# A change to a kernel

A Trainium2 kernel in Tile. Each change is traced through the code before it is run; then its result is given, and at the end why.

## The inputs

From the reference program:

~~~python
kernel_name = 'mk_gnn_preln_d1_gnn_r8_e85c33'
_drawn_inputs = setup_inputs
def setup_inputs(seed: int=0):
    np.random.seed(seed)
    _w = jnp.asarray
    def _rec_inputs():
        import jax
        import jax.numpy as jnp
        _gk = jax.random.key(seed)
        x = -6.415e-05 + 1 * jax.random.normal(jax.random.fold_in(_gk, 1), (1250, 1024), jnp.float32)
        src = jax.random.randint(jax.random.fold_in(_gk, 2), (20000,), 0, 1250, jnp.int32)
        dst = jax.random.randint(jax.random.fold_in(_gk, 3), (20000,), 0, 1250, jnp.int32)
        _o = jnp.argsort(dst, stable=True)
        src = src[_o]
        dst = dst[_o]
        edge_type_8 = jax.random.randint(jax.random.fold_in(_gk, 12), (20000,), 0, 8, jnp.int32)
        return (x, src, dst, edge_type_8)
    x, src, dst, edge_type_8 = _rec_inputs()
    def _L0_gnn_setup():
        import jax, jax.numpy as jnp
        import numpy as np
        N, D, R, E = (1250, 1024, 8, 10000)
        def _rgcn(x, edge_index, edge_type, weight, root, bias):
            src, dst = (edge_index[0], edge_index[1])
            msgs = x[src]
            out = x @ root + bias
            n = x.shape[0]
            for r in range(weight.shape[0]):
                mask = (edge_type == r).astype(x.dtype)
                sums = jax.ops.segment_sum(msgs * mask[:, None], dst, num_segments=n)
                cnt = jax.ops.segment_sum(mask, dst, num_segments=n)
                mean = sums / jnp.maximum(cnt, 1.0)[:, None]
                out = out + mean @ weight[r]
            return out
        key = jax.random.key(seed)
        ks = jax.random.split(key, 8)
        s = 1.0 / np.sqrt(D)
        x = jax.random.normal(ks[0], (N, D), dtype=jnp.float32)
        edge_index = jax.random.randint(ks[1], (2, E), 0, N, dtype=jnp.int64)
        edge_type = jax.random.randint(ks[2], (E,), 0, R, dtype=jnp.int64)
        weight = jax.random.normal(ks[3], (R, D, D), dtype=jnp.float32) * s
        root = jax.random.normal(ks[4], (D, D), dtype=jnp.float32) * s
        bias = jnp.zeros((D,), dtype=jnp.float32)
        w_gate = jax.random.normal(ks[5], (2 * D, D), dtype=jnp.float32) * (1.0 / np.sqrt(2 * D))
        b_gate = jnp.zeros((D,), dtype=jnp.float32)
        return {'x': x, 'edge_index': edge_index, 'edge_type': edge_type, 'weight': weight, 'root': root, 'bias': bias, 'w_gate': w_gate, 'b_gate': b_gate}
    _L0_gnn_all = _L0_gnn_setup()
    _L0_gnn_in = {k: v for k, v in _L0_gnn_all.items() if k in ('weight', 'root', 'bias', 'w_gate', 'b_gate')}
    del _L0_gnn_all
    return {'x': x, 'src': src, 'dst': dst, 'edge_type_8': edge_type_8, 'L0_gnn_weight': _L0_gnn_in['weight'], 'L0_gnn_root': _L0_gnn_in['root'], 'L0_gnn_bias': _L0_gnn_in['bias'], 'L0_gnn_w_gate': _L0_gnn_in['w_gate'], 'L0_gnn_b_gate': _L0_gnn_in['b_gate']}
def setup_inputs(seed=0):
    import zlib
    import numpy as np
    out = dict(_drawn_inputs(seed))
    spreads = {'L0_gnn_bias': (0.0, 0.1), 'L0_gnn_b_gate': (0.0, 0.1)}
    factors = {}
    for name, (base, spread) in spreads.items():
        noise = np.random.default_rng([zlib.crc32(name.encode()), seed]).standard_normal(out[name].shape)
        drawn = base * np.exp(spread * noise) if base else spread * noise
        out[name] = jnp.asarray(drawn.astype(out[name].dtype))
    for name, factor in factors.items():
        out[name] = (out[name] * factor).astype(out[name].dtype)
    return out
~~~

## The kernel

This version passes the check below. Parts that the changes do not touch are left out, as marked.

~~~python
from contextlib import ExitStack
from itertools import zip_longest
import concourse.bass as bass
import concourse.tile as tile
from concourse import mybir
from concourse.masks import make_identity
from concourse._compat import with_exitstack
F32 = mybir.dt.float32
BF16 = mybir.dt.bfloat16
I32 = mybir.dt.int32
AF = mybir.ActivationFunctionType
OP = mybir.AluOpType
# ... lines 13 to 28 left out
):
# ... lines 30 to 33 left out
    P = 128
# ... lines 35 to 38 left out
    KQ = KC // 2
    Q = D // 2
    H = Q // 2
    ND = -(-N // P)
    NP = ND // 2
    NCH = -(-E // P)
# ... lines 45 to 61 left out
    A11, A12, A22, S1, S2, S3, S4 = range(7)
# ... lines 63 to 66 left out
    def block(d):
        return slice(d * P, d * P + nrows(d))
    def nedges(c):
        return P if c < NCH - 1 else EL
    const = ctx.enter_context(tc.tile_pool(name="const", bufs=1))
    keep = ctx.enter_context(tc.tile_pool(name="keep", bufs=1))
    wpool = ctx.enter_context(tc.tile_pool(name="wpool", bufs=1))
    rows = ctx.enter_context(tc.tile_pool(name="rows", bufs=4))
    dram = ctx.enter_context(tc.tile_pool(name="dram", bufs=1, space=bass.MemoryType.DRAM))
    psum = ctx.enter_context(tc.tile_pool(name="psum", bufs=1, space=bass.MemoryType.PSUM))
    h_dram = dram.tile([N, D], F32, name="h_dram")
    u_dram = [dram.tile([N, D], F32, name=f"u_dram{g}") for g in range(G - 1)]
    hr_dram = dram.tile([N, D], F32, name="hr_dram")
    z_dram = dram.tile([N, D], F32, name="z_dram")
    xh_dram = dram.tile([N, D], F32, name="xh_dram")
    last_dram = dram.tile([N, D], F32, name="last_dram")
    keys_dram = dram.tile([NCH * P], I32, name="keys_dram")
    los_dram = dram.tile([NCH * P], I32, name="los_dram")
    y = [dram.tile([(R0[g + 1] - R0[g]) * N, D], F32, name=f"y{g}") for g in range(G)]
    table = dram.tile([G * KEYS * WIDE, 1], I32, name="table")
    table_more = dram.tile([G * KEYS * MORE, 1], I32, name="table_more")
    edges_dram = dram.tile([3, P, NCH], F32, name="edges_dram")
# ... lines 89 to 95 stand in the diff
            self.w, self.old = w, old
        def load(self, i, j, to, queue=None, k=slice(0, KQ)):
            queue = queue or (nc.scalar if self.old else nc.sync)
            queue.dma_start(to[:, k], self.w[i * Q + k.start * P:i * Q + k.stop * P,
                                             j * Q:(j + 1) * Q]
                            .rearrange("(k p) n -> p k n", p=P))
            return to
        def load_first(self, k=slice(0, KQ)):
            old = self.old
            if old is None:
                free = wbuf
                self.place = dict(b11=free[0], t3=free[1], b22=free[2], t1=free[3], t2=free[4],
                                  b21=free[5], t4=free[6])
                self.spare = free[7:]
            else:
                p = old.place
                self.place = dict(b11=old.spare[0], t3=old.spare[1], b22=p["b11"], t1=p["t1"],
                                  t2=p["t2"], b21=p["b22"], t4=p["t3"])
                self.spare = [p["b21"], p["t4"]]
            p = self.place
            self.of = {A11: p["b11"], A12: p["b21"], S4: p["b22"], S1: p["t1"], S2: p["t2"],
                       S3: p["t3"], A22: p["t4"]}
            self.load(0, 0, p["b11"], k=k)
        def load_next(self):
            self.load(0, 1, self.place["t3"], nc.sync)
        def load_b22(self):
            self.load(1, 1, self.place["b22"])
        def load_b21(self):
            self.load(1, 0, self.place["b21"])
        def make_t1(self, k=slice(0, KQ)):
            p = self.place
            nc.vector.tensor_sub(p["t1"][:, k], p["t3"][:, k], p["b11"][:, k])
        def make_t2(self, k=slice(0, KQ)):
            p = self.place
            nc.vector.tensor_sub(p["t2"][:, k], p["b22"][:, k], p["t1"][:, k])
        def make_t3(self):
            p = self.place
            nc.vector.tensor_sub(p["t3"], p["b22"], p["t3"])
        def make_t4(self):
            p = self.place
            nc.vector.tensor_sub(p["t4"], p["b21"], p["t2"])
    class Second:
        def __init__(self, f, i):
            b = f.place["b21"]
            f0, f1 = [t.rearrange("p k n -> p (k n)") for t in f.spare]
            self.b11, self.b12, self.b21, self.b22 = [
                b[:, k:k + 2, c:c + H] for k in (0, 2) for c in (0, H)]
            self.t1, self.t2, self.t3, self.t4 = [
                f0[:, k * Q:(k + 1) * Q].rearrange("p (k n) -> p k n", k=2) for k in range(4)]
            self.s1, self.s2, self.s3, self.s4 = [
                f1[:, k * H:(k + 1) * H].rearrange("p (k n) -> p k n", k=2) for k in range(4)]
            self.p1_p6, self.p5, self.p7 = f1[:, 2 * Q:3 * Q], f1[:, 3 * Q:3 * Q + H], \
                f1[:, 3 * Q + H:]
            self.a11, self.a12, self.a21, self.a22 = [
                h_op[i + o][:, A12, k:k + 2] for o in (0, 1) for k in (0, 2)]
        def right(self, k):
            to, a, b = ((self.t1, self.b12, self.b11), (self.t2, self.b22, self.t1),
                        (self.t3, self.b22, self.b12), (self.t4, self.b21, self.t2))[k]
            nc.vector.tensor_sub(to, a, b)
        def left(self):
            nc.vector.tensor_add(self.s1, self.a21, self.a22)
            nc.vector.tensor_sub(self.s2, self.s1, self.a11)
            nc.vector.tensor_sub(self.s3, self.a11, self.a21)
            nc.vector.tensor_sub(self.s4, self.a12, self.s2)
        def add(self, p, a, b, fresh=False):
            for k in range(2):
                nc.tensor.matmul(p, a[:, k, :], b[:, k, :], start=(fresh and k == 0),
                                 stop=(k == 1), skip_group_check=True)
        def first(self):
            self.b, self.c = [bank()[:, :H] for _ in range(2)]
            self.add(self.b, self.a11, self.b11, True)
            nc.scalar.copy(self.p1_p6[:, :H], self.b)
            self.add(self.c, self.s1, self.t1, True)
            nc.scalar.copy(self.p5, self.c)
        def sixth(self):
            self.add(self.b, self.s2, self.t2)
            nc.scalar.copy(self.p1_p6[:, H:], self.b)
            self.add(self.c, self.s4, self.b22)
        def seventh(self):
            self.add(self.b, self.s3, self.t3)
            nc.scalar.copy(self.p7, self.b)
        def fourth(self):
            self.add(self.b, self.a22, self.t4)
        def second(self):
            self.a = bank()[:, :H]
            self.add(self.a, self.a12, self.b21, True)
        def to_first(self, to):
            nc.vector.tensor_add(to[:, :Q], to[:, :Q], self.p1_p6)
            nc.vector.tensor_add(to[:, H:Q], to[:, H:Q], self.c)
        def second_to_first(self, to):
            nc.vector.tensor_add(to[:, :H], to[:, :H], self.a)
        def to_second(self, to):
            nc.vector.tensor_add(to[:, H:Q], to[:, H:Q], self.p5)
            nc.vector.tensor_add(to[:, H:Q], to[:, H:Q], self.p7)
        def fourth_to_second(self, to):
            nc.vector.tensor_add(to[:, :H], to[:, :H], self.b)
    class Third:
        def __init__(self, f, i, room):
            b = f.place["b22"]
            self.b11, self.b12, self.b21, self.b22 = [
                b[:, k:k + 2, c:c + H] for k in (0, 2) for c in (0, H)]
            self.a11, self.a12, self.a21, self.a22 = [
                h_op[i + o][:, S4, k:k + 2] for o in (0, 1) for k in (0, 2)]
            self.t1, self.t2, self.s1, self.s2 = room
        def sums(self):
            nc.vector.tensor_add(self.s1, self.a21, self.a22)
            nc.vector.tensor_sub(self.t1, self.b12, self.b11)
            nc.vector.tensor_sub(self.s2, self.s1, self.a11)
            nc.vector.tensor_sub(self.t2, self.b22, self.t1)
        def next_sums(self):
            nc.vector.tensor_sub(self.s1, self.a11, self.a21)
            nc.vector.tensor_sub(self.t1, self.b22, self.b12)
            nc.vector.tensor_sub(self.s2, self.a12, self.s2)
            nc.vector.tensor_sub(self.t2, self.b21, self.t2)
        def hold(self):
            self.c0 = psum.tile([P, CG, P], F32, name="ps_n", bufs=1).rearrange("p c k -> p (c k)")
            return self.c0
        def second(self, c):
            Second.add(self, c[:, :H], self.a12, self.b21)
        def first(self):
            self.b = psum.tile([P, 512], F32, name="ps_q", bufs=1)[:, :H]
            self.c = bank()[:, :H]
            self.p = rows.tile([P, Q], F32, name="part", bufs=2)
            Second.add(self, self.b, self.a11, self.b11, True)
            nc.scalar.copy(self.p[:, :H], self.b)
            Second.add(self, self.c, self.s1, self.t1, True)
            Second.add(self, self.b, self.s2, self.t2)
            nc.scalar.copy(self.p[:, H:], self.b)
        def last(self, c):
            Second.add(self, self.b, self.s1, self.t1)
            Second.add(self, self.c0[:, H:], self.s2, self.b22)
            Second.add(self, c[:, :H], self.a22, self.t2)
        def first_to(self, to):
            nc.vector.tensor_add(to, to, self.p)
            nc.vector.tensor_add(to[:, H:], to[:, H:], self.c)
        def fifth_to(self, to):
            nc.vector.tensor_add(to[:, H:], to[:, H:], self.c)
        def last_to(self, to, to1, c):
            nc.vector.tensor_add(to, to, self.c0)
            nc.vector.tensor_add(to1, to1, c)
# ... lines 236 to 241 stand in the diff
            for i in range(KQ):
                k = KQ * half + i
                nc.tensor.transpose(p[:, i, :n], of[:n, k * P:(k + 1) * P], ident[:n, :n])
            to_n, p_n = aop[:, to, :, :n], p[:, :, :n]
            if half and relu:
                nc.vector.tensor_scalar_max(to_n, p_n, 0.0)
            elif half:
                nc.vector.tensor_copy(to_n, p_n)
            else:
                nc.scalar.activation(to_n, p_n, AF.Relu if relu else AF.Copy)
            if n < P:
                nc.gpsimd.memset(aop[:, to, :, n:], 0.0)
    def left(aop, parts=range(4)):
        for k in parts:
            to, add, a, b = ((S1, True, A21, A22), (S2, False, S1, A11), (S4, False, A12, S2),
                             (S3, False, A11, A21))[k]
# ... lines 258 to 264 stand in the diff
        def add(b, i, fresh=False, at=slice(0, Q)):
            for k in range(KQ):
                nc.tensor.matmul(b[:, at], aop[:, i, k, :], w.of[i][:, k, at],
                                 start=(fresh and k == 0), stop=(k == KQ - 1),
                                 skip_group_check=True)
        def done():
            between(step[0])
            step[0] += 1
        def filled(name):
            if fill and name in fill and fill[name]():
                done()
        def p3():
            add(c, S4)
            if third:
                third(c)
            else:
                nc.vector.tensor_add(c12, c12, c)
            done()
            filled("third")
        def p7():
            d = rows.tile([P, Q], F32, name="part", bufs=2)
            add(b, S3)
            nc.scalar.copy(d, b)
            nc.vector.tensor_add(c22, c22, d)
            done()
            filled("seventh")
            return d
        def p2():
            a = bank()
# ... lines 294 to 312 stand in the diff
        filled("sixth")
        if whole and not third:
            p3()
            d = p7()
# ... lines 317 to 331 stand in the diff
                last(b, 0)
            else:
                nc.scalar.copy(c21, b)
        else:
            for j in reversed(range(pieces)):
                at = slice(j * Q // pieces, (j + 1) * Q // pieces)
                b = bank()
                add(b, A22, True, at)
                last(b[:, at], at.start, d[:, at])
        done()
        filled("fourth")
    mats = [weight[r] for r in range(R)] + [root, w_gate[D:, :], w_gate[:D, :]]
    ROOT = R
    NM = len(mats)
    fac = []
    for w in mats:
        fac.append(Factors(w, fac[-1] if fac else None))
    def paired(s, i):
# ... lines 350 to 356 stand in the diff
            t = [h_op[k][:, S2:S3 + 1].rearrange("p a k f -> p (a k f)") for k in (2, 3)]
        else:
            t = [rows.tile([P, D], F32, name="row") for _ in range(2)]
        if two and i == 2:
            t.reverse()
        if two and i % 2 == 0:
            waiting[i] = Second(fac[s], i), t[0]
        def put(i, part, t):
            d = i + part * NP
            n = nrows(d)
            at = slice(d * P, d * P + n)
            if s >= ROOT:
                to = (hr_dram, z_dram)[s - ROOT][at, :]
            else:
                g = max(k for k in range(G) if R0[k] <= s)
                o = (s - R0[g]) * N + d * P
# ... lines 373 to 390 stand in the diff
                new.load_first()
            if (s, i, j) == (0, 0, 3) or (s > 0 and (i, j) == (3, 2)):
                new.load_next()
            if i == NP - 1:
                if j == 0:
                    new.load_b22()
                elif j == 1:
                    new.make_t1()
                elif j == 3:
                    new.load_b21()
                elif j == 4:
                    new.make_t2()
                elif j == 5:
                    new.make_t3()
            between(j)
        def sums(j):
            e = waiting[0][0]
            for k in range(4) if s > EARLY and j == 0 else (j,) if s <= EARLY and j < 4 else ():
# ... lines 409 to 414 stand in the diff
            e, to = waiting[i - i % 2]
            if thirds(s):
                if i % 2 == 0:
                    waiting_third[i] = Third(fac[s], i, room)
                q = waiting_third[i - i % 2]
                q.holds = i % 2 == 0
                def then(c):
                    if q.holds:
                        q.second(c)
# ... lines 424 to 453 stand in the diff
    steps = iter([(s, i) for s in range(NM - 1) for i in range(NP)])
    ident = const.tile([P, P], F32, name="ident")
    make_identity(nc, ident)
    for _ in range(IDLE):
        nc.tensor.matmul(bank()[:, :P], ident, ident, start=True, stop=True)
    eps = const.tile([P, 1], F32, name="eps")
    nc.gpsimd.memset(eps, EPS)
    node = const.tile([P, G, ND], I32, name="node")
    node_key = const.tile([P, G, ND], I32, name="node_key")
    idx = const.tile([P, G, ND, WIDE], I32, name="idx")
    rcp = idx.bitcast(F32)[:, :, :, SLOTS:]
    w_of = const.tile([P, G, ND, SLOTS], F32, name="w_of")
    most = const.tile([P, 2], F32, name="most")
    ids = const.tile([P, ND], I32, name="ids")
    pos_i = const.tile([P, G, ND], I32, name="pos_i")
    n_pass = const.tile([1, 1], I32, name="n_pass")
    apart = const.tile([P, 1], F32, name="apart")
    h_op = [keep.tile([P, 7, KQ, P], F32, name=f"h_op{i}") for i in range(NP)]
    def rows_of(to, of, at, op=OP.bypass):
        nc.gpsimd.indirect_dma_start(
            out=to, out_offset=None, in_=of,
            in_offset=bass.IndirectOffsetOnAxis(ap=at, axis=0), compute_op=op)
# ... lines 476 to 496 left out
        nc.vector.scalar_tensor_tensor(w, at, float(FAR), w, op0=OP.is_lt, op1=OP.mult)
# ... lines 498 to 519 left out
    with ExitStack() as early:
        ix1 = early.enter_context(tc.tile_pool(name="ix1", bufs=1))
        first_part = early.enter_context(ExitStack())
        xpool = first_part.enter_context(tc.tile_pool(name="xpool", bufs=3))
        def load_x(i, part, t=None, pieces=1):
            d = i + part * NP
            n = nrows(d)
            if t is None:
# ... lines 528 to 532 left out
        def scratch(i, part):
            return h_op[i][:, 2 * part:2 * part + 2].rearrange("p a k f -> p (a k f)")
        class Normed:
            def __init__(self, d, xt, ht):
                self.d, self.n, self.xt, self.ht = d, nrows(d), xt, ht
                self.st = xpool.tile([P, 2, 6], F32, name="st")
                self.mv, self.sd, self.rs, self.less = [
                    xpool.tile([P, w], F32, name=name)
                    for name, w in (("mv", 2), ("sd", 1), ("rs", 1), ("less", 1))]
# ... lines 542 to 569 left out
            def with_x(self, to=None):
                n = self.n
                to = self.xt if to is None else to
# ... lines 573 to 585 left out
        def factored(i, blocks):
            for part in range(2):
                transposed(h_op[i], part, blocks[part].ht, blocks[part].n)
        warm = xpool.tile([P, 1], F32, name="warm")
        x0 = [load_x(0, 0, pieces=2)]
        fac[0].load_first(slice(0, 2))
        x0.append(load_x(0, 1, pieces=2))
        nc.scalar.activation(warm, eps, AF.Sqrt)
        fac[0].load(0, 0, fac[0].place["b11"], k=slice(2, KQ))
        fac[0].load_b21()
        fac[0].load_next()
        fac[0].load_b22()
        x1 = [load_x(1, part, scratch(NP - 2, part)) for part in range(2)]
        x2 = [load_x(2, 0, h_op[2][:, S1:S2 + 1].rearrange("p a k f -> p (a k f)")), load_x(2, 1)]
        ix0 = first_part.enter_context(tc.tile_pool(name="ix0", bufs=1))
# ... lines 601 to 604 left out
        for name, of, pad in (("dst", dst, G * KEYS), ("typ", etype, R), ("src", src, 0)):
# ... lines 606 to 614 left out
        b0 = [Normed(part * NP, x0[part], scratch(NP - 1, part)) for part in range(2)]
        for b in b0:
            b.stats(0)
            b.stats(1)
            if b is b0[0]:
                b.spread()
                b.centre(2)
        transposed(h_op[0], 0, b0[0].ht, b0[0].n, True)
# ... lines 623 to 625 left out
        def second_block():
            transposed(h_op[0], 1, b0[1].ht, b0[1].n)
            fac[0].make_t1(slice(0, 2))
            left(h_op[0], (0,))
            fac[0].make_t1(slice(2, KQ))
            left(h_op[0], (1,))
            fac[0].make_t2(slice(0, 2))
            fac[0].make_t2(slice(2, KQ))
            left(h_op[0], (2, 3))
            fac[0].make_t3()
# ... lines 636 to 638 left out
        b1 = [Normed(1 + part * NP, x1[part], scratch(NP - 1 - part, 2)) for part in range(2)]
# ... lines 640 to 645 left out
        first = ix1.tile([P, NCH], F32, name="first")
# ... lines 647 to 649 left out
        before = ix1.tile([P, P], F32, name="before")
        runs = ix1.tile([P, NHI + NTB], F32, name="runs")
        def columns():
# ... lines 653 to 658 left out
            late = ix0.tile([P, 2, P], F32, name="late")
            nc.vector.tensor_single_scalar(late, f["typ"], float(R0[1]), op=OP.is_ge)
            for g in range(2, G):
                nc.vector.scalar_tensor_tensor(late, f["typ"], float(R0[g]), late,
                                               op0=OP.is_ge, op1=OP.add)
            key = ix0.tile([P, 2, P], F32, name="key")
            nc.vector.scalar_tensor_tensor(key, late, float(KEYS), f["dst"],
# ... lines 666 to 681 left out
            for g in range(1, G):
                less = late
# ... lines 684 to 692 left out
            for of, to in ((key, key_col), (row, row_col), (tb, tb_col)):
                p = bank()
# ... lines 695 to 705 left out
            nc.vector.tensor_single_scalar(first, key_col, float(WIDE), op=OP.mult)
# ... lines 707 to 713 left out
        def slots(ix):
            now = {}
            seen = {-1: ix.tile([P, CG, NHI + NTB], F32, name="seen", bufs=3)}
# ... lines 717 to 720 left out
            def one_hots(j):
# ... lines 722 to 729 left out
                is_at = ix.tile([P, CG, NHI + NTB], BF16, name="is_at", bufs=4)
# ... lines 731 to 737 left out
            def count(j):
                cs, o = chunks(j), now[j]
                m = len(cs)
                p = psum.tile([P, CG, P], F32, name="ps_n", bufs=1)[:, :, :NHI + NTB]
# ... lines 742 to 744 left out
                seen[j] = ix.tile([P, CG, NHI + NTB], F32, name="seen", bufs=3)
# ... lines 746 to 750 left out
            def load_keys(j):
                c0, m = j * CG, len(chunks(j))
                for name, of in (("k_bc", keys_dram), ("l_bc", los_dram)):
                    t = now[j][name] = ix.tile([P, CG, P], I32, name=name, bufs=3)
                    nc.sync.dma_start(t[:, :m, :].rearrange("p c e -> p (c e)"),
                                      of[None, c0 * P:(c0 + m) * P].to_broadcast([P, m * P]))
            def as_int(j):
                m = len(chunks(j))
                s_i = now[j]["s_i"] = ix.tile([P, CG, NHI], I32, name="s_i")
                nc.scalar.copy(s_i[:, 0, :], seen[j - 1][:, CG - 1, :NHI])
                if m > 1:
                    nc.scalar.copy(s_i[:, 1:m, :], seen[j][:, :m - 1, :NHI])
# ... lines 763 to 768 left out
            def as_bf16(j):
                m, o = len(chunks(j)), now[j]
                s_b = o["s_b"] = ix.tile([P, CG, 2, NHI], BF16, name="s_b")
                nc.scalar.copy(s_b[:, :m], o["s_2"][:, :m])
# ... lines 773 to 778 left out
            def place(j):
# ... lines 780 to 782 left out
                p = psum.tile([P, 512], F32, name="ps_q", bufs=1)
# ... lines 784 to 788 left out
                own = ix.tile([P, CG, 2, NHI], F32, name="own", bufs=1)
# ... lines 790 to 795 left out
                for i, c in enumerate(cs):
                    junk = ix.tile([P, P], F32, name="junk", bufs=1)
# ... lines 798 to 804 left out
                at = ix.tile([P, CG], F32, name="at")
                nc.vector.tensor_add(at[:, :m], first[:, c0:c1], rank[:, c0:c1])
# ... lines 807 to 818 left out
            for j in range(ng + 3):
                for f, of in ((as_bf16, j - 3), (one_hots, j), (load_keys, j - 1), (as_int, j - 2),
                              (None, None), (count, j - 1), (split, j - 2), (place, j - 3),
                              (to_los, j - 2), (None, None)):
                    if f is None:
# ... lines 824 to 826 left out
        def order():
            with tc.tile_pool(name="sort", bufs=1) as sp:
# ... lines 829 to 873 left out
        def norms():
# ... lines 875 to 877 left out
            fac[0].make_t4()
# ... lines 879 to 883 left out
            left(h_op[1])
# ... lines 885 to 889 left out
            b2 = [Normed(2 + part * NP, x2[part], scratch(NP - 1, part)) for part in range(2)]
# ... lines 891 to 901 left out
            left(h_op[2])
# ... lines 903 to 905 left out
            b3 = [Normed(3 + part * NP, x3[part], scratch(NP - 1, part)) for part in range(2)]
# ... lines 907 to 912 left out
            left(h_op[3])
# ... lines 914 to 918 left out
            for part in range(2):
                ht = xpool.tile([P, D], F32, name="xt") if part else scratch(NP - 1, 1)
                b = Normed(4 + part * NP, x4[part], ht)
# ... lines 922 to 929 left out
                transposed(h_op[4], part, b.ht, b.n)
                b.with_x()
                yield
            left(h_op[4])
            first_part.close()
        def index():
            for _ in zip_longest(norms(), columns()):
                yield
            with tc.tile_pool(name="ix", bufs=2) as ix:
                yield from slots(ix)
            for k, t in enumerate((key_col, row_col.bitcast(F32), rank)):
                nc.sync.dma_start(edges_dram[k], t)
            yield from order()
        todo = index()
        going = [True]
        while going[0]:
            s, i = next(steps)
            def on(j):
                if s > 0 and (i, j) in ((0, 0), (NP - 1, 5)):
                    return
                if going[0]:
                    going[0] = next(todo, 0) is None
            step(s, i, on, second_block if (s, i) == (0, 0) else None)
    with ExitStack() as edges_part:
        gpool = edges_part.enter_context(tc.tile_pool(name="gpool", bufs=GOT))
        upool = edges_part.enter_context(tc.tile_pool(name="upool", bufs=UB))
        small = edges_part.enter_context(tc.tile_pool(name="small", bufs=1))
        drc = small.tile([P, ND], F32, name="drc")
# ... lines 958 to 963 stand in the diff
            if fresh[0]:
                nc.gpsimd.memset(t, 0.0)
                fresh[0] -= 1
            return t
        def weights(g):
            t_w = got()[:, :ND * SLOTS].rearrange("p (d k) -> p d k", k=SLOTS)
            slot_weights(g, idx[:, g, :, :SLOTS], w_of[:, g], t_w, drc)
        def add_slot(u, g, d, k, at, w):
            n = nrows(d)
            t = got()
            nc.gpsimd.indirect_dma_start(
                out=t[:n], out_offset=None, in_=y[g][:, :],
                in_offset=bass.IndirectOffsetOnAxis(ap=at[:n, d, k:k + 1], axis=0),
                bounds_check=y[g].shape[0] - 1, oob_is_err=False)
            w = w[:n, d, k:k + 1]
            nc.vector.scalar_tensor_tensor(u[:n], t[:n], w, u[:n], op0=OP.mult, op1=OP.add)
        us = {}
        def new_u(d):
            return upool.tile([P, D], F32, name="u")
        def first_u(g, d):
            n = nrows(d)
# ... lines 985 to 990 left out
        def edges(g, blocks, to, late=0, more={}):
            nb = len(blocks)
            starts = [late + sum(K[g][d] for d in blocks[:b]) for b in range(nb + 1)]
# ... lines 994 to 996 left out
            u, then = {}, {}
            for t in range(-1, leaves[-1] + 4):
# ... lines 999 to 1002 left out
                for b, d in enumerate(blocks):
                    if t == leaves[b]:
                        then[t + 3] = to(d, u[d])
                if then.get(t):
                    then[t]()
# ... lines 1008 to 1014 left out
            def to(d, u):
                n = nrows(d)
                to_rows(u_dram[g][:, :], u[:n], node[:n, g, d:d + 1], f"u{g}")
            return to
        def spread(e, total, parts):
            said = [0, 0]
            def between(j):
                said[0] += 1
                while said[1] < min(total, -(-total * said[0] // parts)):
                    next(e, None)
                    said[1] += 1
                if said[0] == parts:
                    for _ in e:
                        pass
            return between
        def passes_needed():
            far_k = got()[:, :NHI]
            nc.vector.memset(far_k, 0.0)
            for g in range(G):
                for d in range(ND):
                    if K[g][d] < SLOTS:
                        nc.vector.reduce_max(far_k[:, g * ND + d:g * ND + d + 1],
# ... lines 1037 to 1042 stand in the diff
            nc.tensor.transpose(p[:1, P:2 * P], most[:, 1:2], ident)
            top = const.tile([1, 2], F32, name="top")
            nc.vector.reduce_max(top, p[:1, :2 * P].rearrange("o (a b) -> o a b", a=2), axis=AX.X)
            nc.vector.tensor_scalar(top[:, 0:1], top[:, 0:1], float(MORE - 1 - SLOTS), 0.0,
                                    op0=OP.add, op1=OP.max)
            nc.vector.tensor_single_scalar(top[:, 1:2], top[:, 1:2], 0.0, op=OP.is_gt)
            top_i = const.tile([1, 2], I32, name="top_i")
            nc.vector.tensor_copy(top_i, top)
            nc.vector.tensor_single_scalar(top_i[:, 0:1], top_i[:, 0:1], 2,
                                           op=OP.arith_shift_right)
            nc.vector.tensor_max(n_pass, top_i[:, 0:1], top_i[:, 1:2])
        def beside(e, total, s, i, last):
            between = spread(e, total, 7 * ((last - s) * NP + NP - i))
            while s <= last:
                step(s, i, between)
                s, i = next(steps, (NM, 0))
            return s, i
        s, i = next(steps)
        while s <= EARLY:
            step(s, i)
            s, i = next(steps)
        def beside_group():
# ... lines 1065 to 1075 left out
        while s < R0[1]:
# ... lines 1077 to 1087 left out
        with tc.If(passes > 0):
# ... lines 1089 to 1108 left out
            key_col, row_col, done = [edges_of[:, k * NCH:(k + 1) * NCH] for k in range(3)]
            for k, t in enumerate((key_col, row_col, done)):
                nc.gpsimd.dma_start(t, edges_dram[k])
            row_col = row_col.bitcast(I32)
            nc.vector.tensor_single_scalar(done, done, float(-SLOTS), op=OP.add)
# ... lines 1114 to 1119 left out
            with tc.For_i(0, passes, 1):
                nc.gpsimd.dma_start(table_more.rearrange("(p f) o -> p (f o)", p=P), far_more)
                nc.vector.tensor_single_scalar(under, done, 0.0, op=OP.is_lt)
                nc.vector.tensor_single_scalar(where, done, float(MORE), op=OP.is_ge)
                nc.vector.tensor_add(under, under, where)
                nc.vector.scalar_tensor_tensor(where, key_col, float(MORE), done,
# ... lines 1126 to 1141 left out
                nc.vector.tensor_single_scalar(done, done, float(-MORE), op=OP.add)
# ... lines 1143 to 1153 left out
        def place_of(what, i, part):
            o = ("z", "d").index(what)
            if i % 2:
                w = fac[NM - 1].spare[o].rearrange("p k n -> p (k n)")
                return w[:, part * D:(part + 1) * D]
            return h_op[2 + o][:, 2 * part:2 * part + 2].rearrange("p a k f -> p (a k f)")
# ... lines 1160 to 1162 left out
        def scatter_outs():
            while outs:
# ... lines 1165 to 1167 left out
        PIECES = ((2, Q), (4, H), (4, 0))
# ... lines 1169 to 1182 left out
        def gate_rows(i, j):
            if j == 2 and i + 1 < NP:
# ... lines 1185 to 1198 left out
        def gate_u(i, j):
# ... lines 1200 to 1204 left out
            elif j == 3:
                for part, d, n in pair(i):
                    transposed(h_op[i % 2], part, us.pop(d), n)
                left(h_op[i % 2])
# ... lines 1209 to 1212 left out
        def gate_load(i, j):
# ... lines 1214 to 1218 left out
            elif j == 2:
                while adds:
# ... lines 1221 to 1233 left out
        between = spread(last, LATE + sum(K[LG]) + GOT + 4, 7 * ((NM - 2 - s) * NP + NP - i))
        while s < NM - 1:
            def beside_h(j):
                between(j)
                if (s, i, j) == (NM - 2, NP - 1, 4):
                    gate_bias(0)
                if (s, i) == (NM - 2, NP - 1):
                    gate_u(0, j)
            step(s, i, beside_h)
            s, i = next(steps, (NM, 0))
        for i in range(NP):
            t = [rows.tile([P, D], F32, name="row") for _ in range(2)]
            def finish(part, of, c0, more=None):
# ... lines 1247 to 1250 left out
                if more is None:
# ... lines 1252 to 1256 left out
            def beside_u(j):
                if i == 0 and j == 0:
                    fac[NM - 1].make_t4()
# ... lines 1260 to 1262 left out
                if i + 2 < NP:
# ... lines 1264 to 1271 left out
                if i + 1 < NP:
# ... lines 1273 to 1286 left out
            def finish_last(of, c0, more=None):
                finish(1, of, c0, more)
                if more is not None:
                    scatter_piece(c0, t[1])
            if i < NP - 1:
                product(h_op[i % 2], fac[NM - 1], t, between=beside_u,
                        last=lambda *of: finish(1, *of))
                outs.append((2 * i + 1, t[1]))
            else:
                product(h_op[i % 2], fac[NM - 1], t, between=beside_last, last=finish_last,
                        pieces=2, second=lambda: None,
                        third=lambda c: finish(0, c, Q, rows.tile([P, Q], F32, name="part",
                                                                  bufs=2)))
# ... lines 1300 to 1317 left out
~~~

## The check

Each version is built for the chip and then run in the instruction-level simulator with its race detector on. The run must end, and the outputs must be finite and agree with the reference within bounds. A version can fail by a data race, a semaphore race, a deadlock, NaN or inf, wrong values, a read of memory that it has not written, or a refusal by the build. The simulator fills memory that was never written with NaN and refuses most reads of bytes that still belong to an earlier tile. Tile gives a tile its slot at its first write; tiles of one tag take their slots in the order in which the code first writes them, while other ready work may be reordered; a deadlock over slots is found when the kernel is built.

## Change 1, to the kernel above

~~~diff
--- before.py
+++ after.py
@@ -89,7 +89,9 @@
     val_dram = dram.tile([G, KEYS], F32, name="val_dram")
     node_dram = [dram.tile([KEYS, 1], I32, name=f"node_dram{g}") for g in range(G)]
     def bank():
-        return psum.tile([P, 512], F32, name="ps", bufs=6)
+        return psum.tile([P, 512], F32, name="ps", bufs=4)
+    def lead():
+        return psum.tile([P, 512], F32, name="ps_b", bufs=2)
     wbuf = [wpool.tile([P, KQ, Q], F32, name=f"w{i}") for i in range(9)]
     class Factors:
         def __init__(self, w, old=None):
@@ -236,6 +238,37 @@
             nc.vector.tensor_add(to1.rearrange("p (a n) -> p a n", a=2),
                                  to1.rearrange("p (a n) -> p a n", a=2),
                                  self.b[:, None, :].to_broadcast([P, 2, H]))
+    class First:
+        def __init__(self, f, i, room, p5):
+            b = f.place["b11"]
+            self.b11, self.b12, self.b21, self.b22 = [
+                b[:, k:k + 2, c:c + H] for k in (0, 2) for c in (0, H)]
+            self.a11, self.a12, self.a21, self.a22 = [
+                h_op[i + o][:, A11, k:k + 2] for o in (0, 1) for k in (0, 2)]
+            self.t1, self.t2, self.s1, self.s2 = room
+            self.p5 = p5
+        def sums(self):
+            Third.sums(self)
+        def next_sums(self):
+            Third.next_sums(self)
+        def early(self):
+            self.to0 = lead()
+            self.x, y = bank()[:, :H], bank()[:, :H]
+            Second.add(self, self.x, self.a11, self.b11, True)
+            nc.scalar.copy(self.to0[:, :H], self.x)
+            Second.add(self, y, self.s1, self.t1, True)
+            nc.scalar.copy(self.p5, y)
+            Second.add(self, self.to0[:, :H], self.a12, self.b21)
+            Second.add(self, self.x, self.s2, self.t2)
+            nc.vector.tensor_add(self.to0[:, H:], self.x, self.p5)
+        def late(self):
+            self.to1 = lead()
+            Second.add(self, self.x, self.s1, self.t1)
+            nc.scalar.copy(self.to1[:, :H], self.x)
+            nc.vector.tensor_add(self.to1[:, H:], self.x, self.p5)
+            Second.add(self, self.to0[:, H:], self.s2, self.b22)
+            Second.add(self, self.to1[:, :H], self.a22, self.t2)
+            return self.to0
     def transposed(aop, part, of, n, relu=False):
         for half, to in enumerate(((A11, A12), (A21, A22))[part]):
             p = bank().rearrange("p (k f) -> p k f", k=KQ)
@@ -258,7 +291,7 @@
             (nc.vector.tensor_add if add else nc.vector.tensor_sub)(aop[:, to], aop[:, a],
                                                                      aop[:, b])
     def product(aop, w, to, between=lambda j: None, last=None, pieces=1, whole=True,
-                fill=None, second=None, third=None, inner=None):
+                fill=None, second=None, third=None, inner=None, first=None, early=None):
         c11, c12 = to[0][:, :Q], to[0][:, Q:]
         c21, c22 = to[1][:, :Q], to[1][:, Q:]
         step = [0]
@@ -294,19 +327,34 @@
             add(a, A12, True)
             nc.vector.tensor_add(c11, c11, a)
             done()
-        b = bank()
-        c = inner.hold() if inner and inner.holds else bank()
-        add(b, A11, True)
-        nc.scalar.copy(c11, b)
-        done()
-        filled("first")
-        if second:
-            second()
-            p2()
-        add(c, S1, True)
-        nc.scalar.copy(c22, c)
-        done()
-        filled("fifth")
+        def p1():
+            if first is None:
+                b = lead()
+                add(b, A11, True)
+            else:
+                b = first.late() if inner.holds else first.to1
+            nc.scalar.copy(c11, b)
+            done()
+            filled("first")
+            return b
+        def p5():
+            c = inner.hold() if inner and inner.holds else bank()
+            add(c, S1, True)
+            nc.scalar.copy(c22, c)
+            done()
+            filled("fifth")
+            return c
+        if first and inner.holds:
+            c = p5()
+            b = p1()
+            inner.then(c)
+            done()
+        else:
+            b = p1()
+            if second:
+                second()
+                p2()
+            c = p5()
         add(b, S2)
         nc.scalar.copy(c12, b)
         done()
@@ -317,15 +365,17 @@
             if not second:
                 p2()
         else:
+            if inner and not inner.holds:
+                inner.then(c)
+                done()
+                filled("third")
             d = p7()
             if third:
                 last(d, 0)
-            if inner:
-                inner.then(c)
-                done()
-                filled("third")
-            else:
+            if not inner:
                 p3()
+        if early:
+            early()
         if pieces == 1:
             add(b, A22)
             if last:
@@ -350,7 +400,14 @@
         return s > 0 and i < NP // 2 * 2
     def thirds(s):
         return s > EARLY
-    waiting, waiting_third = {}, {}
+    waiting, waiting_third, waiting_first = {}, {}, {}
+    at_call = [0, 0]
+    def next_first(s, i):
+        if thirds(s) and i == 1:
+            return s, 2
+        if thirds(s + 1) and i == NP - 1 and s + 1 < NM - 1:
+            return s + 1, 0
+        return None
     def step(s, i, between=lambda j: None, second=None):
         two = paired(s, i)
         if (s, i) == (NM - 2, NP - 1):
@@ -373,18 +430,21 @@
                 to = y[g][o:o + n, :]
             nc.sync.dma_start(to, t[:n])
         def beside(j):
+            at_call[:] = i, j
             new = fac[s + 1]
             if i == 0 and j == 0 and s > 0:
                 fac[s].make_t4()
             if two and i == 0:
                 sums(j)
-            if q and i % 2 == 0 and j == 1:
+            if q and i % 2 == 0 and j == 3:
                 q.sums()
             if q and i % 2 and j == 1:
                 q.next_sums()
                 q.first_to(to[:, Q:])
-            if q and i % 2 and j == 4:
+            if q and i % 2 and j == 3:
                 q.fifth_to(t[0][:, Q:])
+            if coming and j == (4 if i == 1 else 2):
+                first_sums()
             if two and (i, j) == (1, 6):
                 Second(fac[s], 2).left()
             if (s, i, j) == (0, 0, 3) or (s > 0 and (i, j) == (3, 0)):
@@ -409,6 +469,13 @@
                 e.right(k)
             if j == (0 if s > EARLY else 4):
                 e.left()
+        coming = next_first(s, i)
+        def first_sums():
+            waiting_first[coming] = First(fac[coming[0]], coming[1], room, p5_room)
+            waiting_first[coming].sums()
+        def early():
+            waiting_first[coming].early()
+            waiting_first[coming].next_sums()
         fill = {}
         q = None
         if two:
@@ -424,30 +491,37 @@
                     else:
                         q.last(c)
                         q.last_to(to[:, Q:], t[0][:, Q:], c)
-                        put(i - 1, 0, to)
                 q.then = then
             if i == 0:
                 fill = dict(sixth=lambda: (e.second(), e.second_to_first(to)))
             elif i == 1:
                 fill = dict(first=lambda: (e.first(), q and q.first(), 0)[-1],
                             fifth=lambda: (e.sixth(), True),
-                            sixth=lambda: (e.seventh(), e.to_first(to), 0)[-1],
-                            seventh=lambda: (e.fourth(), e.to_second(t[0]),
-                                             q or put(i - 1, 0, to), 0)[-1],
-                            third=lambda: (e.fourth_to_second(t[0]), 0)[-1])
+                            sixth=lambda: (e.seventh(), e.to_first(to), 0)[-1])
+                if q:
+                    fill.update(third=lambda: (e.fourth(), e.to_second(t[0]),
+                                               put(i - 1, 0, to), 0)[-1],
+                                seventh=lambda: (e.fourth_to_second(t[0]), 0)[-1])
+                else:
+                    fill.update(seventh=lambda: (e.fourth(), e.to_second(t[0]),
+                                                 put(i - 1, 0, to), 0)[-1],
+                                third=lambda: (e.fourth_to_second(t[0]), 0)[-1])
             elif i == 2:
                 fill = dict(sixth=lambda: e.first(),
                             seventh=lambda: e.sixth(),
-                            third=lambda: (e.seventh(), e.to_first(to), 0)[-1],
                             fourth=lambda: (e.fourth(), True))
+                fill["fourth" if q else "third"] = lambda: (e.seventh(), e.to_first(to), 0)[-1]
+                if q:
+                    fill["fourth"] = lambda: (e.seventh(), e.to_first(to), e.fourth(), True)
             else:
                 fill = dict(first=lambda: (e.to_second(t[0]), e.fourth_to_second(t[0]),
                                            q and q.first(), 0)[-1],
-                            sixth=lambda: (e.second(), True),
-                            seventh=lambda: (e.second_to_first(to), q or put(i - 1, 0, to),
-                                             0)[-1])
+                            sixth=lambda: (e.second(), True))
+                fill["third" if q else "seventh"] = lambda: (e.second_to_first(to),
+                                                             put(i - 1, 0, to), 0)[-1]
         product(h_op[i], fac[s], t, between=beside, whole=not two, fill=fill, second=second,
-                inner=q)
+                inner=q, first=waiting_first.get((s, i - i % 2)) if two else None,
+                early=early if coming else None)
         for part in range(2):
             if part or not two or i % 2:
                 put(i, part, t[part])
@@ -958,6 +1032,7 @@
         inner_pool = edges_part.enter_context(tc.tile_pool(name="inner", bufs=1))
         room = [inner_pool.tile([P, 2, n], F32, name=f"inner{k}")
                 for k, n in enumerate((H, H, P, P))]
+        p5_room = inner_pool.tile([P, H], F32, name="inner4")
         fresh = [GOT]
         def got():
             t = gpool.tile([P, D], F32, name="got")
@@ -1037,6 +1112,8 @@
                                              w_of[:, g, d, K[g][d]:], axis=AX.X)
             nc.vector.reduce_max(most[:, 1:2], far_k, axis=AX.X)
             for _ in range(30):
+                yield
+            while at_call != [NP - 1, 4]:
                 yield
             p = bank()
             nc.tensor.transpose(p[:1, :P], most[:, 0:1], ident)
~~~

### Trace

1. Hunks, in order.
   - `bank()` drops to 4 bufs of tag "ps"; `lead()` adds tag "ps_b" with 2.
   - `class First` splits A11·B11 over a row pair, using `room`, `p5`, two leads and two banks.
   - `product`: `p1` and `p5` become functions, the held case runs p5 first, the odd `inner.then` moves before `p7`, and `early()` runs before A22.
   - `step`: `next_first`, `at_call`, moved `q.sums` and `fifth_to`, new fill tables, `put` moved out of `then`.
   - `p5_room`, [P, 256] fp32.
   - `passes_needed` waits for `[NP - 1, 4]`.

2. PSUM total: 4 "ps" + 2 "ps_b" + 1 "ps_n" + 1 "ps_q" is 8 banks, each tile 2 KiB. This matches the bank count, as 6+1+1 did before. `p5_room` adds 1 KiB per partition; a full SBUF total cannot be formed from the printed lines.

3. Sizes: N=1250 gives ND=10 and NP=5; D=1024 gives Q=512, H=256, KQ=4. Paired rows are i=0..3, and i=4 is alone. `First` for (s,0) starts in (s-1,4); `First` for (s,2) starts in (s,1).

4. Are the callback numbers right? `filled` tests truth, and a nonempty tuple is true.
   - i=0 with q: p5 0, p1 1, `then` 2, S2 3, sixth (a tuple) 4, p7 5, A22 6.
   - i=1: p1 0, p5 1, fifth 2, S2 3, `then` 4, p7 5, A22 6.
   - i=2: p5 0, p1 1, `then` 2, S2 3, p7 4, A22 5, fourth 6.
   - i=3: p1 0, p5 1, S2 2, sixth 3, `then` 4, p7 5, A22 6.
   - i=4: p1 0, p5 1, S2 2, p3 3, p7 4, p2 5, A22 6.

   Seven each, so `spread` still reaches its `parts`.

5. `room` has two users. In (s-1,4), `first_sums` at j=2 writes it, `early` reads it and `next_sums` rewrites it. In (s,0), `late` reads it inside `p1`, before j=1, and `q.sums` now comes at j=3. In (s,1), `q.first` reads, `q.next_sums` rewrites at j=1, and `q.last` reads in `then`; `first_sums` for (s,2) comes at j=4, after that. In (s,2) `late` again precedes j=3. No value is overwritten in code order before its reader, and Tile orders the accesses.

6. Algebra of `First`. After `early`: `to0[:, :H]` = P1 + a12·b21, x = P1+P6, `to0[:, H:]` = x + P5. After `late`: x = P1+P6+P7, `to1[:, :H]` = x + a22·t4, `to1[:, H:]` = x + P5, and `to0[:, H:]` gains s4·b22. The signs match `Third`, whose last product uses the same `b21 - t2`. Both halves of both block rows are complete when `p1` copies them.

7. Written bits: `nc.scalar.copy(self.to0[:, :H], self.x)` seeds PSUM and then a matmul with `start=False` must add. The Trainium skill's PSUM page says engine writes neither set nor clear `has_written`, and a matmul without the flag adds only where the bit is set. So the bank's history decides.
   - "ps_b" is used only by `lead()`. Outside `First`, its sole writer is `add(b, A11, True)`, 512 columns and 128 output partitions, since `transposed` pads with `aop[:, to, :, n:]` zeroed. That sets every bit.
   - `First` never starts a group in a lead, so no bit is cleared; unstarted matmuls leave bits set.
   - First use: in (EARLY,4), b takes one slot and `to0` takes the other, which held (EARLY,3)'s full b. `to1` in (EARLY+1,0) takes the slot of (EARLY,4)'s b. Both seeds have set bits.

   The dedicated tag is what makes the seeds add. x and y are started at width H in "ps", whose other accumulating users start their own groups.

8. Slots of "ps_b": through s, `to0(s,0)`, `to1(s,0)`, `to0(s,2)`, `to1(s,2)`, b of i=4, `to0(s+1,0)`. `to0(s,2)` is first written in (s,1), when `to0(s,0)` ended with (s,0)'s A22. `to1(s,2)` in (s,2) needs `to1(s,0)`, ended in (s,1). b of i=4 follows `to0(s,2)`, and `to0(s+1,0)` follows `to1(s,2)`, ended in (s,3). Two suffice.

9. Slots of "ps": the worst step is (s,1): e.b, e.c, q.c and c make four. q.c ends with `fifth_to` at j=3, e.c with `to_first` in sixth, c with `last_to`, e.b with `fourth_to_second` in seventh. `early` then asks for x and y, after all four. In (s,4), c and p2's bank end before `early`. x lives into (s+1,0), where p5 uses "ps_n"; Second's bank makes two. In (s,3), e.b ends in first; q.c, c and the bank of `e.second` are three. No fifth tile is needed while four await it.

10. Weights. `First` for (s+1,0) reads `fac[s+1].place["b11"]`, which is `fac[s].spare[0]`; `load_first` comes at (3,0). Second's `t4` there is last read in (2, fourth), before it. `load_next` at (3,2) overwrites `spare[1]`, whose `p5` and `p7` are read in i=3's first, before j=1. In (s+1,0), b11 stays until the next factor's `load_b22` at (s+1,4) j=0, after that row's p1. Step (s,4) keeps its old order, so `make_t1` and `load_b21` still follow p5 and p3.

11. Moved reads of `to`. For i=1, `put` runs in third, after `second_to_first` (i=0), `first_to` (j=1), `to_first` (sixth) and `last_to` (in `then`). For i=3 it runs in third, after `to_first` (i=2, fourth) and `second_to_first` in the same tuple. `fifth_to` at j=3 follows c12's copy in both (j=3 and j=2). `q.second(c)` follows c22's copy of P5.

12. Operands: `nc.vector.tensor_add(self.to0[:, H:], self.x, self.p5)` has one PSUM input and fp32 output; the ScalarE copies go PSUM to PSUM in fp32. These are legal. No output is narrow, and start quadrants are all 0.

13. Could `while at_call != [NP - 1, 4]: yield` spin for ever? `beside` sets `at_call` before `between(j)`, so a call at (4,4) resumes the generator with the matching value if its pacing lands there. If no resumption falls on (4,4), the generator never gets past this wait. The driver lines are left out, so this stays a risk without support.

14. `room` is made in the edges part and is now read from (EARLY,4). The loop `while s <= EARLY` stands after it, which suits this. EARLY's value and the index length are left out.

15. Unpaired and early products pass `first=None`, keep p1 then p5, and take b from `lead()`; the gate's `pieces` branch still uses `bank()`.

16. Weighing: no printed line yields a fault. The riskiest access is the unstarted accumulation onto engine-seeded leads, closed by `add(b, A11, True)` being the only starter in "ps_b". The remaining doubts are slot pressure with four banks and the wait at (4,4). The forecast is a pass.

Verdict before the run: it passes the check (chance of passing: 82 in 100).

### Result

The version passed the check. It also gave the right result on a Trainium2 chip.

## Why change 1 passed

A near version deadlocked:

~~~text
DeadlockException: Deadlock detected!
Tile ps_5159 (needed by I-5160, InstMatmult from kernel.py::1115) is waiting for a slot of tag 'ps' (without tag= or offset=, a tile's tag is its name) of pool 'psum' (bufs=4); all of that tag's slots are held by ps_5113, ps_5114, ps_5122, ps_5132.
Tile got_5254 (needed by I-5257, InstDMACopy from kernel.py::1047) is waiting for a slot of tag 'got' (without tag= or offset=, a tile's tag is its name) of pool 'gpool' (bufs=4); all of that tag's slots are held by got_5176, got_5199, got_5204, got_5221.
If the tiles on a line above must be live at the same time, raise bufs= for their tag or give some of them another tag.
[cut]
~~~

From that version to this one:

~~~diff
--- before.py
+++ after.py
@@ -402,4 +402,5 @@
         return s > EARLY
     waiting, waiting_third, waiting_first = {}, {}, {}
+    at_call = [0, 0]
     def next_first(s, i):
         if thirds(s) and i == 1:
@@ -430,4 +431,5 @@
             nc.sync.dma_start(to, t[:n])
         def beside(j):
+            at_call[:] = i, j
             new = fac[s + 1]
             if i == 0 and j == 0 and s > 0:
@@ -1112,4 +1114,6 @@
             for _ in range(30):
                 yield
+            while at_call != [NP - 1, 4]:
+                yield
             p = bank()
             nc.tensor.transpose(p[:1, :P], most[:, 0:1], ident)
~~~

The easiest place to break is tag "ps", cut to `bufs=4`. By the code, row 1 of a paired matrix with `q` holds four at once: `e.b` and `e.c`, then `q.c`, then `c` from p5. Any further `bank()` asked for between calls before one of those ends has no slot.

`passes_needed` makes such a request. Its generator runs inside `between(j)`, so its place depends on pacing. The loop `while at_call != [NP - 1, 4]:` moves it to row 4, after p7. There b is a `lead()`, c ended with p3, and p2's bank and `early`'s two come later.

The near version lacks only the three `at_call` hunks. Its message has a matmul at `kernel.py::1115` waiting for 'ps', all slots held by ps_5113, ps_5114, ps_5122, ps_5132. The last hunk's numbering puts the first transpose after `p = bank()` on that line. Two consecutive ids and two later ones fit the row 1 set; naming the pair is likely, since the message gives no row. The 'got' line is likely a follow-on of the same stall. The four slots of tag "ps" are printed in the code and in the message.

The trace in hindsight. The forecast was right, but the trace closed the real risk only partly. Step 9 found the four live banks of row 1, the deciding count, yet left the bank of `passes_needed` out. Its "No fifth tile is needed while four await it" holds only because of the `at_call` loop, which step 13 examined merely as a possible endless spin.

Step 7: "its sole writer is `add(b, A11, True)`" is false. `add(b, S2)`, `add(b, S3)` and, with one piece, `add(b, A22)` also write that lead; it is the sole starter, so the argument about set bits survives. Step 12 says that the ScalarE copies go PSUM to PSUM; `nc.scalar.copy(self.p5, y)` goes to SBUF, which is legal as well.

The result settles step 13's doubt: the generator does meet (4,4) here. It settles the slot pressure too. Steps 13 and 14 rested on left-out lines.

To carry over. When a PSUM tag loses slots, count the banks live at every point where a side generator may run, and check what pins the generator's own bank request to a point with a free slot.
